# A change to a kernel

A Trainium2 kernel in raw Bass. Each change is traced through the code before it is run; then its result is given, and at the end why.

## The inputs

From the reference program:

~~~python
kernel_name = 'mk_gnn_preln_d2_gnn_r8_b9e438'
~~~

The reference program's inputs, by name, type and shape:

~~~text
x: float32 [6250, 128]
src: int32 [200000]
dst: int32 [200000]
edge_attr_64: float32 [200000, 64]
L0_gnn_W: float32 [128, 128]
L0_gnn_att: float32 [1, 4, 64]
L0_gnn_bias: float32 [128]
L1_gnn_W1: float32 [320, 256]
L1_gnn_b1: float32 [256]
L1_gnn_W2: float32 [256, 128]
L1_gnn_b2: float32 [128]
~~~

## The kernel

This version passes the check below. Parts that the changes do not touch are left out, as marked.

~~~python
from contextlib import ExitStack
import concourse.bass as bass
from concourse import mybir
F32 = mybir.dt.float32
BF16 = mybir.dt.bfloat16
I32 = mybir.dt.int32
ALU = mybir.AluOpType
ACT = mybir.ActivationFunctionType
X = mybir.AxisListType.X
P = 128
NODES, EDGES = 6250, 200000
D, HEADS, OC, ED, HID = 128, 4, 32, 64, 256
NB = -(-NODES // P)
NODES_P = NB * P
G = 8
GE = G * P
NG = -(-EDGES // GE)
EDGES_P = NG * GE
BLK = P // 2
NBK = NODES_P // BLK
NGS = -(-((EDGES + NBK * (P - 1)) // P) // (2 * G)) * 2
TILES = NGS * G
SLOTS = TILES * P
LAST = (EDGES - (NG - 1) * GE) // G
EPS = 1e-5
SLOPE = 0.2
F_KEY, F_LOW, F_DST, F_SD, F_IDX, REC = ED, ED + 1, ED + 2, ED + 3, ED + 7, ED + 8
FILL = 26
HF = HEADS + 1
HALF_ROW = 32
# ... lines 31 to 39 left out
def first(k, n=1):
    return isinstance(k, int) and k < n
def freed(eng, sem, k, per=1):
    if not first(k, 2):
        eng.wait_ge(sem, (k - 1) * per)
class Chain:
    def __init__(self, eng, sem):
        self.eng, self.sem, self.n = eng, sem, 0
# ... lines 48 to 51 left out
def row(ap, *dims):
    return ap.unsqueeze(1).to_broadcast(list(dims))
def col(ap, *dims):
    return ap.unsqueeze(len(dims) - 1).to_broadcast(list(dims))
def build(nc, x, src, dst, ea, W, att, bias, W1, b1, W2, b2, out):
    dram = lambda name, shape, dt: nc.dram_tensor(name, shape, dt).ap()
# ... lines 58 to 68 left out
    with ExitStack() as top:
        def sb(name, shape, dt, ctx=top):
            return ctx.enter_context(nc.sbuf_tensor(name, shape, dt))
        def pb(name, ctx, dt=F32):
            return ctx.enter_context(nc.psum_tensor(name, [P, 2048 // (4 if dt == F32 else 2)], dt))
        def sem(name):
            return top.enter_context(nc.semaphore(name))
        iota_i = sb("iota_i", [P, P], I32)
        part_i = sb("part_i", [P, 1], I32)
        iota = sb("iota", [P, P], F32)
# ... lines 79 to 85 left out
        in_half = sb("in_half", [P, 1], F32)
        blk = sb("blk", [HALF_ROW + 1, TILES], I32)
        wgt = sb("wgt", [P, HEADS, NB], F32)
        def normed_product(block, ctx, tag, xs, wx, ncol, ready, evacuate, follow=None):
# ... lines 90 to 100 left out
            def _(v):
                link = Chain(v, s_ch)
                ready(v)
                link(v.tensor_reduce(st[:, 0, :], xs[:, :, :], X, ALU.add))
                link(v.tensor_scalar(st[:, 1, :], st[:, 0, :], 1.0 / D, None, ALU.mult))
                link(v.tensor_tensor(cent[:, :, :], xs[:, :, :], col(st[:, 1, :], P, NB, D), ALU.subtract))
                link(v.tensor_tensor(sq[:, :, :], cent[:, :, :], cent[:, :, :], ALU.mult))
                link(v.tensor_reduce(st[:, 2, :], sq[:, :, :], X, ALU.add))
                v.tensor_scalar(st[:, 3, :], st[:, 2, :], 1.0 / D, EPS, ALU.mult, ALU.add).then_inc(s_var, 1)
                v.wait_ge(s_std, 1)
                link(v.reciprocal(st[:, 1, :], st[:, 0, :]))
                def normed(b, par):
                    freed(v, s_t, b)
                    v.tensor_scalar(hb[:, par, :], cent[:, bass.ds(b, 1), :].rearrange("p o d -> p (o d)"),
                                    st[:, 1, bass.ds(b, 1)], 0.0, ALU.mult, ALU.max).then_inc(s_h, 1)
                    if follow and not first(b):
                        follow(v, b - 1, 1 - par, s_ev)
                pairs(v, normed, NB)
                if follow:
                    follow(v, NB - 1, (NB - 1) % 2, s_ev)
            @block.tensor
            def _(pe):
                ready(pe)
                def product(b, par):
                    pe.wait_ge(s_h, b + 1)
                    freed(pe, s_hT, b)
                    pe.transpose(tp[par][:, 0:P], hb[:, par, :], ident[:, :]).then_inc(s_t, 1)
                    pe.wait_ge(s_hT, b + 1)
                    freed(pe, s_ev, b)
                    pe.matmul(mp[par][:, 0:ncol], hT[:, par, :], wx[:, 0:ncol], start=True, stop=True).then_inc(s_mm, 1)
                pairs(pe, product, NB)
            @block.scalar
            def _(act):
                act.wait_ge(s_var, 1)
                act.activation(st[:, 0, :], st[:, 3, :], ACT.Sqrt).then_inc(s_std, 1)
                def moved(b, par):
                    act.wait_ge(s_t, b + 1)
                    freed(act, s_mm, b)
                    act.activation(hT[:, par, :], tp[par][:, 0:P], ACT.Copy).then_inc(s_hT, 1)
                    act.wait_ge(s_mm, b + 1)
                    evacuate(act, b, par, mp[par], s_ev)
                pairs(act, moved, NB)
        with ExitStack() as edges:
# ... lines 144 to 155 left out
            with ExitStack() as ctx:
# ... lines 157 to 173 left out
                def _(sp):
                    sp.dma_start(xs[:, :, :], x.rearrange("(b p) d -> p b d", p=P)).then_inc(s_in, 16)
                    sp.dma_start(wx[:, 0:D], W).then_inc(s_in, 16)
                    sp.dma_start(attb[:, :, :, :].rearrange("p h s c -> p (h s c)"),
                                 att.rearrange("o h c -> o (h c)").to_broadcast([P, 2 * HEADS * OC])).then_inc(s_in, 16)
                    sp.dma_start(ints[:, 0, :, :], src_v).then_inc(s_int, 16)
                    sp.dma_start(dst_i[:, :, :], dst_v).then_inc(s_int, 16)
                    sp.wait_ge(s_pad, 2)
                    for k in range(8):
                        n = TILES * HF // 8
                        sp.dma_start(head_d[0:SLOTS, :].rearrange("(p c) f -> p (c f)", p=P)[:, k * n:(k + 1) * n],
                                     zero[:, :]).then_inc(s_fill, 16)
                    rows = rec_d.rearrange("(p k c) f -> k p (c f)", p=P, c=FILL)
                    with sp.Fori(0, TILES // FILL) as k:
                        sp.dma_start(rows[bass.ds(k, 1), :, :].rearrange("o p n -> (o p) n"),
                                     pad[:, :, :].rearrange("p c f -> p (c f)")).then_inc(s_fill, 16)
                    sp.wait_ge(s_low, 1)
                    sp.dma_start(low_src_v, low_src[:, :, :]).then_inc(s_lowst, 16)
                    sp.dma_start(low_dst_v, low_dst[:, :, :]).then_inc(s_lowst, 16)
                    sp.wait_ge(s_lowst, 32)
                    sp.wait_ge(s_fill, 16 * (8 + TILES // FILL))
                @block.gpsimd
                def _(pool):
                    pool.iota(iota_i[:, :], [[1, P]], base=0, channel_multiplier=0).then_inc(s_iota, 1)
                    pool.iota(part_i[:, :], [[0, 1]], base=0, channel_multiplier=1).then_inc(s_iota, 1)
                    pool.memset(ones[:, :], 1.0).then_inc(s_iota, 1)
                    pool.memset(pad[:, :, :], 0.0).then_inc(s_iota, 1)
                    pool.memset(zero[:, :], 0.0).then_inc(s_pad, 1)
                    pool.wait_ge(s_iota, 4)
                    pool.memset(pad[:, :, F_KEY:F_DST + 1], -1.0).then_inc(s_pad, 1)
# ... lines 204 to 237 left out
                def ready(eng):
                    eng.wait_ge(s_wx, 1)
                    eng.wait_ge(s_in, 48)
                def evacuate(act, b, par, ps, moved):
                    if not first(b, 2):
                        act.wait_ge(s_hs[par], (b - par) * 8)
                    act.activation(hrow[:, par, :], ps[:, 0:D], ACT.Copy).then_inc(s_hst, 1)
                    act.activation(head[:, bass.ds(b, 1), 0:HEADS].rearrange("p o h -> p (o h)"), ps[:, D:D + HEADS], ACT.Copy)
                    act.activation(tab_sd[:, :, bass.ds(b, 1)].rearrange("p h o -> p (h o)"),
                                   ps[:, D + HEADS:D + 2 * HEADS], ACT.Copy).then_inc(moved, 1)
                    act.wait_ge(s_hst, b + 1)
                    act.dma_start(h_d.rearrange("(b p) d -> b p d", p=P)[bass.ds(b, 1), :, :].rearrange("o p d -> (o p) d"),
# ... lines 250 to 252 left out
                def _(act):
                    act.wait_ge(s_hs[0], 16 * (NB - NB // 2))
                    act.wait_ge(s_hs[1], 16 * (NB // 2))
            with ExitStack() as ctx:
# ... lines 257 to 262 left out
                def _(v):
                    v.memset(cnt[:, :, :], 0.0).then_inc(s_cnt, 1)
                    def add(g, par):
                        v.wait_ge(s_hist, g + 1)
                        v.wait_ge(s_cnt, g + 1)
                        v.tensor_tensor(cnt[:, :, :].rearrange("p s a -> p (s a)"), cnt[:, :, :].rearrange("p s a -> p (s a)"),
                                        hist[par][:, 0:G * NB], ALU.add).then_inc(s_cnt, 1)
                    def onehot(g, par):
                        freed(v, s_hist, g)
                        v.tensor_tensor(oh_low[:, par, :, :], col(low_src[:, bass.ds(g, 1), :].rearrange("p o j -> p (o j)"), P, G, P),
                                        row(iota_b[:, :], P, G, P), ALU.is_equal)
                        v.tensor_tensor(oh_high[:, par, :, :], col(high_src[:, bass.ds(g, 1), :].rearrange("p o j -> p (o j)"), P, G, NB),
                                        row(iota_b[:, 0:NB], P, G, NB), ALU.is_equal).then_inc(s_oh, 1)
                        if not first(g):
                            add(g - 1, 1 - par)
                    pairs(v, onehot, NG)
                    add(NG - 1, (NG - 1) % 2)
                @block.tensor
                def _(pe):
                    def count(g, par):
                        pe.wait_ge(s_oh, g + 1)
                        if not first(g, 2):
                            pe.wait_ge(s_cnt, g)
                        for j in range(G):
                            mm = pe.matmul(hist[par][:, j * NB:(j + 1) * NB], oh_low[:, par, j, :], oh_high[:, par, j, :],
                                           start=True, stop=True)
                        mm.then_inc(s_hist, 1)
                    pairs(pe, count, NG)
            with ExitStack() as ctx:
# ... lines 292 to 297 left out
                last = sb("last", [P, 1], F32, ctx)
# ... lines 299 to 305 left out
                def _(pool):
                    pool.iota(tile_i[:, :], [[1, TILES]], base=0, channel_multiplier=0).then_inc(s_pi, 1)
                @block.vector
                def _(v):
# ... lines 310 to 338 left out
                    v.wait_ge(s_pi, 1)
                    v.tensor_scalar(tile_f[:, :], tile_i[:, :], last[:, 0:1], None, ALU.is_ge).then_inc(s_ge, 1)
                    v.wait_ge(s_bp, 1)
                    for k in range(4):
# ... lines 343 to 347 left out
                def _(pe):
                    pe.wait_ge(s_deg, 1)
                    pe.matmul(sums[:, 0:NB], above[:, :], deg[:, :], start=True, stop=True).then_inc(s_sum, 1)
                    for s in range(2):
                        pe.matmul(sums[:, (1 + s) * NB:(2 + s) * NB], halves[:, s, :], deg[:, :], start=True, stop=True
                                  ).then_inc(s_sum, 1)
                    pe.wait_ge(s_ge, 1)
                    for k in range(4):
                        mm = pe.matmul(bp[k][0:HALF_ROW + 1, 0:part4], ones[0:NBK, 0:HALF_ROW + 1], tile_f[0:NBK, k * part4:(k + 1) * part4],
                                       start=True, stop=True)
                    mm.then_inc(s_bp, 1)
            with ExitStack() as ctx:
                oh_low = sb("c_oh_low", [P, 2, G, P], BF16, ctx)
# ... lines 361 to 375 left out
                rec = sb("rec", [P, 2, G, REC], F32, ctx)
# ... lines 377 to 389 left out
                def _(sp):
                    def load(g, par):
                        if not first(g, 2):
                            sp.wait_ge(s_eq, g - 1)
                            sp.wait_ge(s_ohT, g - 1)
                        one = bass.ds(g, 1)
                        for to, of in ((src_row, src), (lsrc_row, low_src_d), (ldst_row, low_dst_d)):
                            sp.dma_start(to[:, par, :, :].rearrange("p q j -> p (q j)"),
                                         of.rearrange("(g e) -> g e", e=GE)[one, :].to_broadcast([P, GE])).then_inc(s_ld[par], 16)
                    pairs(sp, load, NG)
                @block.scalar
                def _(act):
                    def turned_onehots(g, par):
                        act.wait_ge(s_ld[par], (g - par) * 24 + 48)
                        if not first(g, 2):
                            act.wait_ge(s_sd, (g - 1) * 4)
                        for oh, low in ((ohT_src, lsrc_row), (ohT_dst, ldst_row)):
                            act.activation(oh[:, par, :, :], low[:, par, :, :], ACT.Abs, bias=minus_part[:, 0:1]
                                           ).then_inc(s_away, 1)
                        for k, oh in enumerate((ohT_src, ohT_dst)):
                            act.wait_ge(s_away, g * 2 + (k + 1))
                            ins = act.activation(oh[:, par, :, :], oh[:, par, :, :], ACT.Relu, bias=one_col[:, 0:1], scale=-1.0)
                        ins.then_inc(s_ohT, 1)
                    def load(g, par):
                        turned_onehots(g, par)
                        if not first(g, 2):
                            act.wait_ge(s_sc[par], (g - par) * (8 * G))
                        act.dma_start(rec[:, par, :, 0:ED], ea_v[bass.ds(g, 1), :, :, :].rearrange("o p j f -> (o p) j f")
                                      ).then_inc(s_ea[par], 16)
                    act.wait_ge(s_z, 1)
                    pairs(act, load, NG)
                @block.gpsimd
                def _(pool):
                    for a in range(NB):
                        pool.indirect_dma_start(head_d, bass.IndirectOffsetOnAxis(ap=head_i[:, a:a + 1], axis=0),
                                                head[:, a, :], None).then_inc(s_heads, 16)
                    def scatter(g, par):
                        pool.wait_ge(s_rec, g + 1)
                        pool.wait_ge(s_ea[par], (g - par) * 8 + 16)
                        pool.sem_inc(s_go, 1)
                        n = P if not isinstance(g, int) or g < NG - 1 else LAST
                        for j in range(G):
                            pool.indirect_dma_start(rec_d, bass.IndirectOffsetOnAxis(ap=place[0:n, par, j:j + 1], axis=0),
                                                    rec[0:n, par, j, :], None).then_inc(s_sc[par], 16)
                    scatter(0, 0)
                    scatter(1, 1)
                    with pool.Fori(1, NG // 2 - 1) as i:
                        scatter(i * 2, 0)
                        scatter(i * 2 + 1, 1)
                    scatter(NG - 2, 0)
                    scatter(NG - 1, 1)
                    pool.wait_ge(s_heads, 16 * NB)
                    pool.wait_ge(s_sc[0], 8 * G * NG)
                    pool.wait_ge(s_sc[1], 8 * G * NG)
                @block.vector
                def _(v):
                    v.tensor_scalar(minus_part[:, :], part[:, 0:1], -1.0, None, ALU.mult)
                    v.memset(one_col[:, :], 1.0)
                    v.memset(rec[:, :, :, :], 0.0).then_inc(s_z, 1)
                    def prepare(g, par):
                        one = bass.ds(g, 1)
# ... lines 451 to 453 left out
                        v.tensor_tensor(oh_high[:, par, :, :], col(tile(high_src), P, G, NB), row(iota_b[:, 0:NB], P, G, NB),
                                        ALU.is_equal).then_inc(s_oh, 1)
                        v.wait_ge(s_ld[par], (g - par) * 24 + 48)
                        v.tensor_tensor(oh_dst[:, par, :, :], col(tile(high_dst), P, G, NB), row(iota_b[:, 0:NB], P, G, NB), ALU.is_equal)
                        if not first(g):
# ... lines 459 to 517 left out
                def _(pe):
                    def look_up(g, par):
                        pe.wait_ge(s_oh, g + 1)
                        if not first(g, 2):
                            pe.wait_ge(s_tab, g - 1)
                        for j in range(G):
                            mm = pe.matmul(hist[par][:, j * NB:(j + 1) * NB], oh_low[:, par, j, :], oh_high[:, par, j, :],
                                           start=True, stop=True)
                        mm.then_inc(s_hist, 1)
                        pe.wait_ge(s_ohT, g + 1)
                        if not first(g):
                            pe.wait_ge(s_tab, g)
                        freed(pe, s_pick, g)
                        for j in range(G):
                            mm = pe.matmul(pos_ps[par][:, j * NB:(j + 1) * NB], ohT_src[:, par, :, j], cnt[:, j, :],
                                           start=True, stop=True)
                        mm.then_inc(s_pos, 1)
                        for q in range(4):
                            if not first(g):
                                pe.wait_ge(s_picksd, (g - 1) * 4 + (q + 1))
                            for k in range(2):
                                mm = pe.matmul(sd_ps[q][:, k * HEADS * NB:(k + 1) * HEADS * NB], ohT_dst[:, par, :, 2 * q + k],
                                               tab_sd[:, :, :].rearrange("p h a -> p (h a)"), start=True, stop=True)
                            mm.then_inc(s_sd, 1)
                    pairs(pe, look_up, NG)
        with ExitStack() as soft:
            S = TILES
# ... lines 545 to 548 left out
            with ExitStack() as ctx:
# ... lines 550 to 565 left out
                NSCAN = 5
# ... lines 567 to 569 left out
                def _(sp):
                    sp.dma_start(fld[:, :, :], recs[:, :, F_KEY:F_SD + HEADS]).then_inc(s_in, 16)
                    sp.dma_start(hd[:, :, :], head_d[0:SLOTS, :].rearrange("(p c) f -> p c f", p=P)).then_inc(s_in, 16)
                    sp.wait_ge(s_e0, 1)
                    sp.dma_start(edge[1:P, 0:1], recs[0:P - 1, S - 1, F_KEY:F_KEY + 1],
                                 allow_slow_non_contiguous=True).then_inc(s_in, 16)
                    sp.dma_start(edge[0:P - 1, 1:2], recs[1:P, 0, F_KEY:F_KEY + 1],
                                 allow_slow_non_contiguous=True).then_inc(s_in, 16)
                    sp.wait_ge(s_lr, 1)
                    sp.dma_start(low_row_d.rearrange("(p c) -> p c", p=P), lowrow[:, :]).then_inc(s_ls, 16)
                    sp.wait_ge(s_ls, 16)
                @block.tensor
                def _(pe):
                    for k in range(NSCAN):
                        pe.wait_ge(s_endr, k + 1)
                        pe.transpose(tps[0][0:HF, 0:P], ends[:, 0, :], ident[:, :])
                        pe.transpose(tps[1][0:HF, 0:P], ends[:, 1, :], ident[:, :]).then_inc(s_endt, 1)
                        pe.wait_ge(s_carr, k + 1)
                        pe.transpose(tps[2][:, 0:HF], carT[:, 1:P + 1], ident[0:HF, 0:HF]).then_inc(s_cart, 1)
                @block.scalar
                def _(act):
                    for n in range(2):
                        act.wait_ge(s_mr, n + 1)
                        if n == 0:
                            e = act.activation(al[:, :, :], al[:, :, :], ACT.Exp)
                        else:
                            e = act.activation(sc[:, :, :], sc[:, :, :], ACT.Exp, scale=-1.0)
                        e.then_inc(s_exp, 1)
                @block.vector
                def _(v):
# ... lines 600 to 616 left out
                    def segments(k, outs, datas, op, back):
# ... lines 618 to 624 left out
                        for c, o in enumerate(outs):
                            v.tensor_copy(ends[:, 0, c:c + 1], o[:, 0:1] if back else o[:, S - 1:S])
                        v.tensor_copy(ends[:, 1, :], full[:, d:d + 1].to_broadcast([P, HF])).then_inc(s_endr, 1)
                        v.wait_ge(s_endt, k + 1)
                        v.tensor_copy(endsT[:, 0, :], tps[0][0:HF, 0:P])
# ... lines 630 to 672 left out
            with ExitStack() as ctx:
# ... lines 674 to 681 left out
                def _(v):
                    def weigh(g, par):
                        tile = lambda a: a[:, bass.ds(g * G, G)]
                        freed(v, s_acc, g)
                        v.tensor_tensor(oh_high[:, par, :, :], col(tile(high_dst), P, G, NB), row(iota_b[:, 0:NB], P, G, NB),
                                        ALU.is_equal).then_inc(s_hi, 1)
                        v.tensor_tensor(oh_low[:, par, :, :], col(tile(low_dst), P, G, P), row(iota_b[:, :], P, G, P), ALU.is_equal)
                        v.wait_ge(s_hi, g + 1)
                        for h in range(HEADS):
                            ins = v.tensor_tensor(oh_w[:, par, :, h, :], oh_high[:, par, :, :],
                                                  col(al[:, h, bass.ds(g * G, G)], P, G, NB), ALU.mult)
                        ins.then_inc(s_w, 1)
                    pairs(v, weigh, NGS)
                    v.wait_ge(s_acc, NGS)
                    v.tensor_copy(wgt[:, :, :].rearrange("p h a -> p (h a)"), acc[:, 0:HEADS * NB]).then_inc(s_out, 1)
                @block.tensor
                def _(pe):
                    def gather(g, par):
                        pe.wait_ge(s_w, g + 1)
                        for j in range(G):
                            mm = pe.matmul(acc[:, 0:HEADS * NB], oh_low[:, par, j, :],
                                           oh_w[:, par, j, :, :].rearrange("p h a -> p (h a)"),
                                           start=first(g) and j == 0, stop=isinstance(g, int) and g == NGS - 1 and j == G - 1,
                                           skip_group_check=True)
                        mm.then_inc(s_acc, 1)
                    pairs(pe, gather, NGS)
        pw = sb("pw", [P, NBK, HID], F32)
        with ExitStack() as ctx:
# ... lines 710 to 716 left out
            with ExitStack() as c2:
# ... lines 718 to 720 left out
                def _(sp):
                    sp.dma_start(x2[:, :, :], x.rearrange("(b p) d -> p b d", p=P)).then_inc(s_in, 16)
                    sp.dma_start(hh[:, :, :], h_d.rearrange("(b p) d -> p b d", p=P)).then_inc(s_in, 16)
                    sp.dma_start(bias_b[:, :], bias.rearrange("(o f) -> o f", o=1).to_broadcast([P, D])).then_inc(s_in, 16)
                    sp.dma_start(b1_b[:, :], b1.rearrange("(o f) -> o f", o=1).to_broadcast([P, HID])).then_inc(s_in, 16)
                    sp.dma_start(b2_b[:, :], b2.rearrange("(o f) -> o f", o=1).to_broadcast([P, D])).then_inc(s_in, 16)
                    sp.dma_start(w1[:, :, :], W1[0:2 * D, :].rearrange("(s d) f -> d s f", s=2)).then_inc(s_in, 16)
                    sp.dma_start(pw[0:ED, :, :], W1[2 * D:2 * D + ED, :].unsqueeze(1).to_broadcast([ED, NBK, HID])).then_inc(s_w, 16)
                    sp.wait_ge(s_in, 96)
                @block.vector
                def _(v):
                    link = Chain(v, s_ch)
                    v.wait_ge(s_in, 96)
                    for h in range(HEADS):
                        sl = hh[:, :, h * OC:(h + 1) * OC]
                        ins = v.tensor_tensor(sl, sl, col(wgt[:, h, :], P, NB, OC), ALU.mult)
                    link(ins)
                    link(v.tensor_tensor(hh[:, :, :], hh[:, :, :], row(bias_b[:, :], P, NB, D), ALU.add))
                    v.tensor_tensor(x2[:, :, :], x2[:, :, :], hh[:, :, :], ALU.add).then_inc(s_x2, 1)
                    v.wait_ge(s_x2, 1)
            with ExitStack() as c3:
# ... lines 742 to 756 left out
                def _(sp):
                    sp.wait_ge(s_xb, NB)
                    sp.dma_start(x2_d.rearrange("(b p) d -> p b d", p=P), x2[:, :, :]).then_inc(s_xs, 16)
                    sp.wait_ge(s_xs, 16)
                    sp.wait_ge(s_w, 16)
                @block.vector
                def _(v):
                    link = Chain(v, s_nc)
                    link(v.tensor_reduce(st[:, 0, :], x2[:, :, :], X, ALU.add))
                    link(v.tensor_scalar(st[:, 1, :], st[:, 0, :], 1.0 / D, None, ALU.mult))
                    link(v.tensor_tensor(cent[:, :, :], x2[:, :, :], col(st[:, 1, :], P, NB, D), ALU.subtract))
                    link(v.tensor_tensor(sq[:, :, :], cent[:, :, :], cent[:, :, :], ALU.mult))
                    link(v.tensor_reduce(st[:, 2, :], sq[:, :, :], X, ALU.add))
                    v.tensor_scalar(st[:, 3, :], st[:, 2, :], 1.0 / D, EPS, ALU.mult, ALU.add).then_inc(s_var, 1)
                    v.wait_ge(s_std, 1)
                    link(v.reciprocal(st[:, 1, :], st[:, 0, :]))
                    def moved(b, par):
                        v.wait_ge(s_p, b + 1)
                        v.tensor_tensor(pw[ED:P, bass.ds(b * 2, 2), :], pp[par][ED:P, :].rearrange("p (s f) -> p s f", s=2),
                                        row(b1_b[ED:P, :], BLK, 2, HID), ALU.add).then_inc(s_pm, 1)
                    def normed(b, par):
                        freed(v, s_t, b)
                        v.tensor_scalar(hb[:, par, :], cent[:, bass.ds(b, 1), :].rearrange("p o d -> p (o d)"),
                                        st[:, 1, bass.ds(b, 1)], 0.0, ALU.mult, ALU.max).then_inc(s_h, 1)
                        xb = x2[:, bass.ds(b, 1), :].rearrange("p o d -> p (o d)")
                        v.scalar_tensor_tensor(out=xb, in0=b2_b[:, :], scalar=deg[:, bass.ds(b, 1)], in1=xb,
                                               op0=ALU.mult, op1=ALU.add).then_inc(s_xb, 1)
                        if not first(b):
                            moved(b - 1, 1 - par)
                    pairs(v, normed, NB)
                    moved(NB - 1, (NB - 1) % 2)
                @block.tensor
                def _(pe):
                    def product(b, par):
                        pe.wait_ge(s_h, b + 1)
                        freed(pe, s_hT, b)
                        pe.transpose(tp[par][:, 0:P], hb[:, par, :], ident[:, :]).then_inc(s_t, 1)
                        pe.wait_ge(s_hT, b + 1)
                        freed(pe, s_qm, b)
                        pe.matmul(qp[par][:, 0:HID], hT[:, par, :], w1[:, 1, :], start=True, stop=True).then_inc(s_q, 1)
                        freed(pe, s_pm, b)
                        for s in range(2):
                            mm = pe.matmul(pp[par][ED:P, s * HID:(s + 1) * HID], hT[:, par, s * BLK:(s + 1) * BLK], w1[:, 0, :],
                                           start=True, stop=True)
                        mm.then_inc(s_p, 1)
                    pairs(pe, product, NB)
                @block.scalar
                def _(act):
                    act.wait_ge(s_var, 1)
                    act.activation(st[:, 0, :], st[:, 3, :], ACT.Sqrt).then_inc(s_std, 1)
                    def moved(b, par):
                        act.wait_ge(s_t, b + 1)
                        freed(act, s_p, b)
                        act.activation(hT[:, par, :], tp[par][:, 0:P], ACT.Copy).then_inc(s_hT, 1)
                        act.wait_ge(s_q, b + 1)
                        if not first(b, 2):
                            act.wait_ge(s_qs[par], (b - par) * 8)
                        act.activation(qrow[:, par, :], qp[par][:, 0:HID], ACT.Copy).then_inc(s_qm, 1)
                        act.wait_ge(s_qm, b + 1)
                        act.dma_start(q_d.rearrange("(b p) d -> b p d", p=P)[bass.ds(b, 1), :, :].rearrange("o p d -> (o p) d"),
                                      qrow[:, par, :]).then_inc(s_qs[par], 16)
                    pairs(act, moved, NB)
                    act.wait_ge(s_qs[0], 16 * (NB - NB // 2))
                    act.wait_ge(s_qs[1], 16 * (NB // 2))
        agg = sb("agg", [P, NB, HID], F32)
        with ExitStack() as ctx:
            PG, LAG = G // 2, 2
            rec = sb("g_rec", [P, 2, G, REC], F32, ctx)
            lrow = sb("g_lrow", [P, 2, GE], BF16, ctx)
            mix = sb("g_mix", [P, 2, G, P], F32, ctx)
            oh = sb("g_oh", [P, 2, G, P], F32, ctx)
            qg = sb("g_q", [P, 2, G, HID], F32, ctx)
            hid = sb("g_hid", [P, PG, 2, HID], F32, ctx)
            tp = [pb(f"g_tp{k}", ctx) for k in range(2)]
            hp = [pb(f"g_hp{k}", ctx) for k in range(4)]
            ap = [pb(f"g_ap{k}", ctx) for k in range(2)]
            s_ld = [sem(f"g_loaded{k}") for k in range(2)]
            s_q = [[sem(f"g_gathered{k}_{u}") for u in range(PG)] for k in range(2)]
            s_oh, s_ohT, s_az = sem("g_onehot_ready"), sem("g_onehotT_ready"), sem("agg_zeroed")
            s_tp, s_eaT, s_hp, s_pre = sem("g_turned"), sem("g_eaT_ready"), sem("g_product"), sem("g_pre_ready")
            s_hid, s_ap, s_agg = sem("g_hidden_ready"), sem("g_tile_summed"), sem("g_added")
            s_go2, s_tb, s_lb = sem("gather_begun"), sem("g_turn_begun"), sem("g_load_begun")
            block = ctx.enter_context(nc.Block())
            @block.sync
            def _(sp):
                def load(g, par):
                    if not first(g, 2):
                        for u in range(PG):
                            sp.wait_ge(s_q[par][u], (g - par) * 16)
                        sp.sem_inc(s_lb, 1)
                        sp.wait_ge(s_oh, g - 1)
                        sp.wait_ge(s_ohT, g - 1)
                        sp.sem_inc(s_lb, 1)
                        sp.wait_ge(s_tp, (g - 1) * 2)
                    one = bass.ds(g, 1)
                    sp.dma_start(rec[:, par, :, :],
                                 rec_d.rearrange("(g j p) f -> g p j f", p=P, j=G)[one, :, :, :]
                                 .rearrange("o p j f -> (o p) j f")).then_inc(s_ld[par], 16)
                    sp.dma_start(lrow[ED:P, par, :], low_row_d.rearrange("(g e) -> g e", e=GE)[one, :]
                                 .to_broadcast([BLK, GE])).then_inc(s_ld[par], 16)
                pairs(sp, load, NGS)
            @block.gpsimd
            def _(pool):
                def gather(g, par):
                    pool.wait_ge(s_ld[par], (g - par) * 16 + 32)
                    pool.sem_inc(s_go2, 1)
                    for j in range(G):
                        if j % 2 == 0 and not first(g, 2):
                            pool.wait_ge(s_hid, (g - 2) * PG + (j // 2 + 1))
                            pool.sem_inc(s_go2, 1)
                        pool.indirect_dma_start(qg[:, par, j, :], None, q_d,
                                                bass.IndirectOffsetOnAxis(ap=rec[:, par, j, F_IDX:F_IDX + 1].bitcast(I32), axis=0)
                                                ).then_inc(s_q[par][j // 2], 16)
                pairs(pool, gather, NGS)
            @block.vector
            def _(v):
                v.memset(agg[:, :, :], 0.0).then_inc(s_az, 1)
                v.wait_ge(s_az, 1)
                def turned_onehot(g, par):
                    v.wait_ge(s_ld[par], (g - par) * 16 + 32)
                    if not first(g, 2):
                        v.wait_ge(s_hp, (g - 1) * PG)
                    v.tensor_scalar(mix[ED:P, par, :, :].rearrange("p j q -> p (j q)"), lrow[ED:P, par, :], in_half[ED:P, 0:1],
                                    None, ALU.is_equal).then_inc(s_ohT, 1)
                def onehot(g, par):
                    if not first(g, 2):
                        v.wait_ge(s_ap, (g - 1) * G)
                    v.tensor_tensor(oh[:, par, :, :], rec[:, par, :, F_LOW:F_LOW + 1].to_broadcast([P, G, P]),
                                    row(iota[:, :], P, G, P), ALU.is_equal).then_inc(s_oh, 1)
                def add(g, par, u):
                    v.wait_ge(s_q[par][u], (g - par) * 16 + 32)
                    v.wait_ge(s_hp, g * PG + (u + 1))
                    v.tensor_tensor(qg[:, par, 2 * u:2 * u + 2, :], hp[u][:, :].rearrange("p (k f) -> p k f", k=2),
                                    qg[:, par, 2 * u:2 * u + 2, :], ALU.add).then_inc(s_pre, 1)
                def collect(g, u, begin=False):
                    for k in range(2):
                        j = 2 * u + k
                        b = v.value_load(blk[HALF_ROW:HALF_ROW + 1, bass.ds(g * G + j, 1)], min_val=0, max_val=NB - 1)
                        v.wait_ge(s_ap, g * G + (j + 1))
                        if not (begin and j == 0):
                            v.wait_ge(s_agg, g * G + j)
                        to = agg[:, bass.ds(b, 1), :].rearrange("p o f -> p (o f)")
                        v.tensor_tensor(to, to, ap[k][:, 0:HID], ALU.add).then_inc(s_agg, 1)
                def group(g, par, last=False):
                    for u in range(PG):
                        add(g, par, u)
                        if u >= LAG + 1:
                            collect(g, u - LAG - 1, begin=first(g))
                        elif not first(g):
                            collect(g - 1, PG + u - LAG - 1)
                        if u == 0 and not last:
                            turned_onehot(g + 1, 1 - par)
                        if u == 2 and not last:
                            onehot(g + 1, 1 - par)
                turned_onehot(0, 0)
                onehot(0, 0)
                group(0, 0)
                group(1, 1)
                with v.Fori(1, NGS // 2 - 1) as i:
                    group(i * 2, 0)
                    group(i * 2 + 1, 1)
                group(NGS - 2, 0)
                group(NGS - 1, 1, last=True)
                for u in range(PG - LAG - 1, PG):
                    collect(NGS - 1, u)
            @block.scalar
            def _(act):
                def turned(g, par):
                    for k in range(2):
                        act.wait_ge(s_tp, g * 2 + (k + 1))
                        if k == 0 and not first(g, 2):
                            act.wait_ge(s_hp, (g - 1) * PG)
                        act.activation(mix[0:ED, par, 4 * k:4 * k + 4, :].rearrange("p j e -> p (j e)"),
                                       tp[k][0:ED, :], ACT.Copy).then_inc(s_eaT, 1)
                def group(g, par, last=False):
                    for u in range(PG):
                        if u == 2 and not last:
                            turned(g + 1, 1 - par)
                        if not first(g):
                            act.wait_ge(s_ap, (g - 1) * G + (2 * u + 2))
                        act.wait_ge(s_pre, g * PG + (u + 1))
                        act.activation(hid[:, u, :, :], qg[:, par, 2 * u:2 * u + 2, :], ACT.Relu).then_inc(s_hid, 1)
                turned(0, 0)
                group(0, 0)
                group(1, 1)
                with act.Fori(1, NGS // 2 - 1) as i:
                    group(i * 2, 0)
                    group(i * 2 + 1, 1)
                group(NGS - 2, 0)
                group(NGS - 1, 1, last=True)
            @block.tensor
            def _(pe):
                def turn(g, par):
                    pe.wait_ge(s_ld[par], (g - par) * 16 + 32)
                    for k in range(2):
                        if not first(g):
                            pe.wait_ge(s_eaT, g * 2 - 2 + (k + 1))
                        pe.sem_inc(s_tb, 1)
                        for j in range(4):
                            mm = pe.transpose(tp[k][0:ED, j * P:(j + 1) * P], rec[:, par, 4 * k + j, 0:ED], ident[:, :])
                        mm.then_inc(s_tp, 1)
                def blocks_of(g, u):
                    return [pe.value_load(blk[0:1, bass.ds(g * G + 2 * u + k, 1)], min_val=0, max_val=NBK - 1) for k in range(2)]
                def hidden(g, par, u, b):
                    if u == 0:
                        pe.wait_ge(s_ohT, g + 1)
                    if u % 2 == 0:
                        pe.wait_ge(s_eaT, g * 2 + (u // 2 + 1))
                    if not first(g):
                        pe.wait_ge(s_pre, (g - 1) * PG + (u + 1))
                    for k in range(2):
                        mm = pe.matmul(hp[u][:, k * HID:(k + 1) * HID], mix[:, par, 2 * u + k, :],
                                       pw[:, bass.ds(b[k], 1), :].rearrange("p o f -> p (o f)"), start=True, stop=True)
                    mm.then_inc(s_hp, 1)
                def summed(g, par, u, begin=False):
                    if u == 0:
                        pe.wait_ge(s_oh, g + 1)
                    pe.wait_ge(s_hid, g * PG + (u + 1))
                    for k in range(2):
                        j = 2 * u + k
                        if not (begin and j < 2):
                            pe.wait_ge(s_agg, g * G + (j - 1) if j >= 1 else g * G - 1)
                        pe.matmul(ap[k][:, 0:HID], oh[:, par, j, :], hid[:, u, k, :], start=True, stop=True).then_inc(s_ap, 1)
                def group(g, par, last=False):
                    b = blocks_of(g, 0)
                    for u in range(PG):
                        hidden(g, par, u, b)
                        if u < PG - 1:
                            b = blocks_of(g, u + 1)
                        if u >= LAG:
                            summed(g, par, u - LAG, begin=first(g))
                        elif not first(g):
                            summed(g - 1, 1 - par, PG + u - LAG)
                        if u == 1 and not last:
                            turn(g + 1, 1 - par)
                turn(0, 0)
                group(0, 0)
                group(1, 1)
                with pe.Fori(1, NGS // 2 - 1) as i:
                    group(i * 2, 0)
                    group(i * 2 + 1, 1)
                group(NGS - 2, 0)
                group(NGS - 1, 1, last=True)
                for u in range(PG - LAG, PG):
                    summed(NGS - 1, 1, u)
        with ExitStack() as ctx:
            DEEP = 2
            x2 = sb("x2_out", [P, NB, D], F32, ctx)
            w2 = sb("w2", [P, 2, D], F32, ctx)
            aT = sb("aT", [P, DEEP, 2, P], F32, ctx)
            tp = [pb(f"o_tp{k}", ctx) for k in range(DEEP)]
            op = [pb(f"o_op{k}", ctx) for k in range(4)]
            s_in, s_op, s_x, s_o = sem("o_inputs"), sem("o_product"), sem("o_row_ready"), sem("o_stored")
            s_t, s_aT = sem("o_turned"), sem("o_aT_ready")
            block = ctx.enter_context(nc.Block())
            full_b, half_b = NODES // P, NB // 2
            @block.sync
            def _(sp):
                sp.dma_start(w2[:, :, :], W2.rearrange("(s p) d -> p s d", p=P)).then_inc(s_in, 16)
                sp.dma_start(x2[:, :, :], x2_d.rearrange("(b p) d -> p b d", p=P)).then_inc(s_in, 16)
                sp.wait_ge(s_x, half_b)
                sp.dma_start(out[0:half_b * P, :].rearrange("(b p) d -> p b d", p=P), x2[:, 0:half_b, :]).then_inc(s_o, 16)
                sp.wait_ge(s_x, NB)
                sp.dma_start(out[half_b * P:full_b * P, :].rearrange("(b p) d -> p b d", p=P), x2[:, half_b:full_b, :]).then_inc(s_o, 16)
                sp.dma_start(out[full_b * P:NODES, :], x2[0:NODES - full_b * P, full_b, :]).then_inc(s_o, 16)
                sp.wait_ge(s_o, 48)
            @block.vector
            def _(v):
                v.wait_ge(s_in, 32)
                for b in range(NB):
                    v.wait_ge(s_op, b + 1)
                    v.tensor_tensor(x2[:, b, :], x2[:, b, :], op[b % 4][:, 0:D], ALU.add).then_inc(s_x, 1)
            @block.scalar
            def _(act):
                for b in range(NB):
                    act.wait_ge(s_t, b + 1)
                    if b >= DEEP:
                        act.wait_ge(s_op, b - DEEP + 1)
                    act.activation(aT[:, b % DEEP, :, :].rearrange("p s n -> p (s n)"), tp[b % DEEP][:, 0:2 * P], ACT.Copy
                                   ).then_inc(s_aT, 1)
            @block.tensor
            def _(pe):
                def turn(b):
                    if b >= DEEP:
                        pe.wait_ge(s_aT, b - DEEP + 1)
                    pe.sem_inc(s_tb, 1)
                    for s in range(2):
                        mm = pe.transpose(tp[b % DEEP][:, s * P:(s + 1) * P], agg[:, b, s * P:(s + 1) * P], ident[:, :])
                    mm.then_inc(s_t, 1)
                turn(0)
                pe.wait_ge(s_in, 32)
                for b in range(NB):
                    if b + 1 < NB:
                        turn(b + 1)
                    if b >= 4:
                        pe.wait_ge(s_x, b - 3)
                    pe.wait_ge(s_aT, b + 1)
                    for s in range(2):
                        mm = pe.matmul(op[b % 4][:, 0:D], aT[:, b % DEEP, s, :], w2[:, s, :], start=(s == 0), stop=(s == 1))
                    mm.then_inc(s_op, 1)
def kernel(x, src, dst, edge_attr_64, L0_gnn_W, L0_gnn_att, L0_gnn_bias, L1_gnn_W1, L1_gnn_b1, L1_gnn_W2, L1_gnn_b2):
    import numpy as np
# ... lines 1059 to 1070 left out
    args = [nc.dram_tensor(n, a.shape, mybir.dt.from_np(a.dtype), kind="ExternalInput").ap() for n, a in arrays.items()]
    out = nc.dram_tensor("out", (NODES, D), F32, kind="ExternalOutput").ap()
# ... lines 1073 to 1076 left out
~~~

## The check

Each version is built for the chip and then run in the instruction-level simulator with its race detector on. The run must end, and the outputs must be finite and agree with the reference within bounds. A version can fail by a data race, a semaphore race, a deadlock, NaN or inf, wrong values, a read of memory that it has not written, or a refusal by the build. The simulator fills memory that was never written with NaN and refuses most reads of bytes that still belong to an earlier tile. The race detector takes semaphore waits and drains, with what follows from them, as order. Queue order serves between TensorE's matmuls and transposes, except in the row-tile case below; on another engine it does not order a compute instruction's write after an earlier compute instruction's read, whatever the distance. It also counts as data races, when nothing orders them, two engines on one PSUM bank and 32-partition quadrant, reads included; two matmuls from different row tiles of one tiling mode into one bank and quadrant; and two Pool instructions in which different Q7 cores both read or both write the same 16 partitions, the cores being counted from each operand's start partition. A wait on an engine's compute instruction covers its earlier compute instructions. Most reads of SBUF or PSUM bytes last written under another tensor's name are refused, padding included.

## Change 1, to the kernel above

~~~diff
--- before.py
+++ after.py
@@ -820,7 +820,7 @@
                     act.wait_ge(s_qs[1], 16 * (NB // 2))
         agg = sb("agg", [P, NB, HID], F32)
         with ExitStack() as ctx:
-            PG, LAG = G // 2, 2
+            PG, HG = G // 2, G // 2
             rec = sb("g_rec", [P, 2, G, REC], F32, ctx)
             lrow = sb("g_lrow", [P, 2, GE], BF16, ctx)
             mix = sb("g_mix", [P, 2, G, P], F32, ctx)
@@ -844,9 +844,8 @@
                         for u in range(PG):
                             sp.wait_ge(s_q[par][u], (g - par) * 16)
                         sp.sem_inc(s_lb, 1)
-                        sp.wait_ge(s_oh, g - 1)
-                        sp.wait_ge(s_ohT, g - 1)
-                        sp.sem_inc(s_lb, 1)
+                        sp.wait_ge(s_oh, (g - 1) * 2)
+                        sp.wait_ge(s_ohT, (g - 1) * 2)
                         sp.wait_ge(s_tp, (g - 1) * 2)
                     one = bass.ds(g, 1)
                     sp.dma_start(rec[:, par, :, :],
@@ -872,44 +871,46 @@
             def _(v):
                 v.memset(agg[:, :, :], 0.0).then_inc(s_az, 1)
                 v.wait_ge(s_az, 1)
-                def turned_onehot(g, par):
-                    v.wait_ge(s_ld[par], (g - par) * 16 + 32)
-                    if not first(g, 2):
-                        v.wait_ge(s_hp, (g - 1) * PG)
-                    v.tensor_scalar(mix[ED:P, par, :, :].rearrange("p j q -> p (j q)"), lrow[ED:P, par, :], in_half[ED:P, 0:1],
-                                    None, ALU.is_equal).then_inc(s_ohT, 1)
-                def onehot(g, par):
-                    if not first(g, 2):
-                        v.wait_ge(s_ap, (g - 1) * G)
-                    v.tensor_tensor(oh[:, par, :, :], rec[:, par, :, F_LOW:F_LOW + 1].to_broadcast([P, G, P]),
-                                    row(iota[:, :], P, G, P), ALU.is_equal).then_inc(s_oh, 1)
+                def turned_onehot(g, par, half):
+                    if half == 0:
+                        v.wait_ge(s_ld[par], (g - par) * 16 + 32)
+                    cols = slice(half * HG * P, (half + 1) * HG * P)
+                    v.tensor_scalar(mix[ED:P, par, half * HG:(half + 1) * HG, :].rearrange("p j q -> p (j q)"),
+                                    lrow[ED:P, par, cols], in_half[ED:P, 0:1], None, ALU.is_equal).then_inc(s_ohT, 1)
+                def onehot(g, par, half):
+                    js = slice(half * HG, (half + 1) * HG)
+                    v.tensor_tensor(oh[:, par, js, :], rec[:, par, js, F_LOW:F_LOW + 1].to_broadcast([P, HG, P]),
+                                    row(iota[:, :], P, HG, P), ALU.is_equal).then_inc(s_oh, 1)
                 def add(g, par, u):
                     v.wait_ge(s_q[par][u], (g - par) * 16 + 32)
                     v.wait_ge(s_hp, g * PG + (u + 1))
                     v.tensor_tensor(qg[:, par, 2 * u:2 * u + 2, :], hp[u][:, :].rearrange("p (k f) -> p k f", k=2),
                                     qg[:, par, 2 * u:2 * u + 2, :], ALU.add).then_inc(s_pre, 1)
-                def collect(g, u, begin=False):
-                    for k in range(2):
-                        j = 2 * u + k
-                        b = v.value_load(blk[HALF_ROW:HALF_ROW + 1, bass.ds(g * G + j, 1)], min_val=0, max_val=NB - 1)
-                        v.wait_ge(s_ap, g * G + (j + 1))
-                        if not (begin and j == 0):
-                            v.wait_ge(s_agg, g * G + j)
-                        to = agg[:, bass.ds(b, 1), :].rearrange("p o f -> p (o f)")
-                        v.tensor_tensor(to, to, ap[k][:, 0:HID], ALU.add).then_inc(s_agg, 1)
+                def node_block(g, j):
+                    return v.value_load(blk[HALF_ROW:HALF_ROW + 1, bass.ds(g * G + j, 1)], min_val=0, max_val=NB - 1)
+                def collect(g, j, b):
+                    v.wait_ge(s_ap, g * G + (j + 1))
+                    if not (first(g) and j == 0):
+                        v.wait_ge(s_agg, g * G + j)
+                    to = agg[:, bass.ds(b, 1), :].rearrange("p o f -> p (o f)")
+                    v.tensor_tensor(to, to, ap[j // 2 % 2][:, j % 2 * HID:(j % 2 + 1) * HID], ALU.add).then_inc(s_agg, 1)
                 def group(g, par, last=False):
                     for u in range(PG):
                         add(g, par, u)
-                        if u >= LAG + 1:
-                            collect(g, u - LAG - 1, begin=first(g))
-                        elif not first(g):
-                            collect(g - 1, PG + u - LAG - 1)
-                        if u == 0 and not last:
-                            turned_onehot(g + 1, 1 - par)
-                        if u == 2 and not last:
-                            onehot(g + 1, 1 - par)
-                turned_onehot(0, 0)
-                onehot(0, 0)
+                        sums = [(g, j) if j >= 0 else (g - 1, G + j) for j in (2 * u - 5, 2 * u - 4) if j >= 0 or not first(g)]
+                        bs = [node_block(*at) for at in sums]
+                        if len(sums) == 2:
+                            collect(*sums[0], bs[0])
+                        if not last:
+                            if u < 2:
+                                turned_onehot(g + 1, 1 - par, u)
+                            else:
+                                onehot(g + 1, 1 - par, u - 2)
+                        if sums:
+                            collect(*sums[-1], bs[-1])
+                for half in range(2):
+                    turned_onehot(0, 0, half)
+                    onehot(0, 0, half)
                 group(0, 0)
                 group(1, 1)
                 with v.Fori(1, NGS // 2 - 1) as i:
@@ -917,26 +918,26 @@
                     group(i * 2 + 1, 1)
                 group(NGS - 2, 0)
                 group(NGS - 1, 1, last=True)
-                for u in range(PG - LAG - 1, PG):
-                    collect(NGS - 1, u)
+                for j in range(3, G):
+                    collect(NGS - 1, j, node_block(NGS - 1, j))
             @block.scalar
             def _(act):
-                def turned(g, par):
-                    for k in range(2):
-                        act.wait_ge(s_tp, g * 2 + (k + 1))
-                        if k == 0 and not first(g, 2):
-                            act.wait_ge(s_hp, (g - 1) * PG)
-                        act.activation(mix[0:ED, par, 4 * k:4 * k + 4, :].rearrange("p j e -> p (j e)"),
-                                       tp[k][0:ED, :], ACT.Copy).then_inc(s_eaT, 1)
+                def turned(g, par, k):
+                    act.wait_ge(s_tp, g * 2 + (k + 1))
+                    if k == 0 and not first(g, 2):
+                        act.wait_ge(s_hp, (g - 1) * PG)
+                    act.activation(mix[0:ED, par, HG * k:HG * (k + 1), :].rearrange("p j e -> p (j e)"),
+                                   tp[k][0:ED, :], ACT.Copy).then_inc(s_eaT, 1)
                 def group(g, par, last=False):
                     for u in range(PG):
-                        if u == 2 and not last:
-                            turned(g + 1, 1 - par)
                         if not first(g):
                             act.wait_ge(s_ap, (g - 1) * G + (2 * u + 2))
                         act.wait_ge(s_pre, g * PG + (u + 1))
                         act.activation(hid[:, u, :, :], qg[:, par, 2 * u:2 * u + 2, :], ACT.Relu).then_inc(s_hid, 1)
-                turned(0, 0)
+                        if u >= 2 and not last:
+                            turned(g + 1, 1 - par, u - 2)
+                turned(0, 0, 0)
+                turned(0, 0, 1)
                 group(0, 0)
                 group(1, 1)
                 with act.Fori(1, NGS // 2 - 1) as i:
@@ -958,9 +959,8 @@
                 def blocks_of(g, u):
                     return [pe.value_load(blk[0:1, bass.ds(g * G + 2 * u + k, 1)], min_val=0, max_val=NBK - 1) for k in range(2)]
                 def hidden(g, par, u, b):
-                    if u == 0:
-                        pe.wait_ge(s_ohT, g + 1)
                     if u % 2 == 0:
+                        pe.wait_ge(s_ohT, g * 2 + (u // 2 + 1))
                         pe.wait_ge(s_eaT, g * 2 + (u // 2 + 1))
                     if not first(g):
                         pe.wait_ge(s_pre, (g - 1) * PG + (u + 1))
@@ -969,24 +969,21 @@
                                        pw[:, bass.ds(b[k], 1), :].rearrange("p o f -> p (o f)"), start=True, stop=True)
                     mm.then_inc(s_hp, 1)
                 def summed(g, par, u, begin=False):
-                    if u == 0:
-                        pe.wait_ge(s_oh, g + 1)
+                    if u % 2 == 0:
+                        pe.wait_ge(s_oh, g * 2 + (u // 2 + 1))
+                    if not (begin and u < 2):
+                        pe.wait_ge(s_agg, g * G + 2 * (u - 1) if u >= 1 else g * G - 2)
                     pe.wait_ge(s_hid, g * PG + (u + 1))
                     for k in range(2):
-                        j = 2 * u + k
-                        if not (begin and j < 2):
-                            pe.wait_ge(s_agg, g * G + (j - 1) if j >= 1 else g * G - 1)
-                        pe.matmul(ap[k][:, 0:HID], oh[:, par, j, :], hid[:, u, k, :], start=True, stop=True).then_inc(s_ap, 1)
+                        pe.matmul(ap[u % 2][:, k * HID:(k + 1) * HID], oh[:, par, 2 * u + k, :], hid[:, u, k, :],
+                                  start=True, stop=True).then_inc(s_ap, 1)
                 def group(g, par, last=False):
-                    b = blocks_of(g, 0)
                     for u in range(PG):
-                        hidden(g, par, u, b)
-                        if u < PG - 1:
-                            b = blocks_of(g, u + 1)
-                        if u >= LAG:
-                            summed(g, par, u - LAG, begin=first(g))
+                        if u == PG - 1:
+                            summed(g, par, 0, begin=first(g))
                         elif not first(g):
-                            summed(g - 1, 1 - par, PG + u - LAG)
+                            summed(g - 1, 1 - par, u + 1, begin=first(g - 1))
+                        hidden(g, par, u, blocks_of(g, u))
                         if u == 1 and not last:
                             turn(g + 1, 1 - par)
                 turn(0, 0)
@@ -997,7 +994,7 @@
                     group(i * 2 + 1, 1)
                 group(NGS - 2, 0)
                 group(NGS - 1, 1, last=True)
-                for u in range(PG - LAG, PG):
+                for u in range(1, PG):
                     summed(NGS - 1, 1, u)
         with ExitStack() as ctx:
             DEEP = 2
~~~

### Trace

1. Hunks (G=8, PG=HG=4, NGS=204).
- a. `LAG` is replaced by `HG`.
- b. SP `load`: `s_oh` and `s_ohT` waits become `(g-1)*2`; one `sem_inc(s_lb)` goes.
- c. DVE: `turned_onehot` and `onehot` are split in halves (`mix[ED:P]`, `oh`); the waits on `s_hp` and `s_ap` in them are removed. `collect` works per tile and reads `ap[j//2%2][:, j%2*HID:...]`. The order in `group` is new.
- d. DVE tail: `collect` for j=3..7.
- e. ACT: `turned` is split by k and issued after the Relu of u=2,3.
- f. PE `hidden`: `s_ohT` wait per half.
- g. PE `summed`: `s_oh` wait per half, one `s_agg` wait, both matmuls into `ap[u%2]`. `summed` now precedes `hidden`.
- h. PE tail: `summed` for u=1..3.

`pairs` is left out; it is unchanged by this diff.

2. Streams. H=hidden, S=summed, A=add, C=collect, R=Relu.
- PE group g: S(g-1,1) H(g,0) S(g-1,2) H(g,1) turn(g+1) S(g-1,3) H(g,2) S(g,0) H(g,3).
- DVE `sums` uses j in (2u-5, 2u-4): u=0 gives (g-1,3),(g-1,4); u=1 gives (g-1,5),(g-1,6); u=2 gives (g-1,7),(g,0); u=3 gives (g,1),(g,2).
- For g=0, u=2 gives only (0,0), collected once by `sums[-1]`. The collects run in global order n=8g+j, and the tail finishes 3..7, so `s_agg >= g*G+j` counts correctly.

3. The `ap` banks. Each `ap` tile is [P,512] fp32, one 2 KiB bank. S(g,u) issues two matmuls into `ap[u % 2][:, k * HID:(k + 1) * HID]`, each with `.then_inc(s_ap, 1)`. Tile j=2u is k=0 (columns 0:256) and j=2u+1 is k=1 (columns 256:512), over all 128 partitions of the same bank. `collect` reads `ap[j // 2 % 2]`, column half `j % 2`, so the addresses match the writer. Each matmul has start and stop set and nothing accumulates; the second start clears bits, not data.

4. Is the read of an even tile ordered after the odd tile's matmul into the same bank? C(g,j) has `v.wait_ge(s_ap, g * G + (j + 1))`.
- For C(0,0) that is `s_ap >= 1`, met when the k=0 matmul of S(0,0) completes.
- The k=1 matmul is the next PE instruction, with no wait before it, and raises `s_ap` to 2.
- DVE instructions before C(0,0) are A(0,2), which waits `s_hp >= 3` (H(0,2), issued before S(0,0)), then `onehot(1,1,0)`, which has no wait left, then the value load. None of these covers the k=1 matmul.
- So the DVE read of `ap[0][:, 0:256]` is unordered with the PE write of `ap[0][:, 256:512]`: two engines, one bank, all four quadrants.
- The Trainium skill, "PSUM — Partial Sum Buffer", states that two engines on one bank and quadrant collide even at disjoint columns. The check counts this as a data race.
- In the passing code the two tiles of a pair went to `ap[0]` and `ap[1]`, so `s_ap >= j+1` covered the only write of that bank.

5. Do other even tiles have the same gap?
- C(0,2) waits `s_ap >= 3`, the k=0 matmul of S(0,1). Before it on DVE are A(0,3) (`s_hp >= 4`, H(0,3), ahead of S(0,1)) and C(0,1) (`s_ap >= 2`). The matmul that makes 4 is uncovered.
- Middle trip g=100: C(99,4) waits 797. It follows A(100,0), with `s_hp >= 401`; H(100,0) precedes S(99,2) on PE. The matmul that makes 798 is uncovered.
- Tail: C(203,4) and C(203,6) have the same form.

Every even tile carries the conflict. Odd tiles wait for the second matmul and are clean.

6. Bank reuse by PE. S(g,u) overwrites the bank of the pair two back, tiles up to 8g+2u-3, which needs `s_agg >= 8g+2u-2`. The line gives `g*G + 2*(u-1)` for u>=1 and `g*G-2` for u=0, the same value. It is skipped only for S(0,0) and S(0,1): `begin=first(g - 1)` holds at g=1, with u<2 only for u=1. S(0,2) waits for 2. This reuse is ordered.

7. Removed wait `s_hp >= (g-1)*PG` in `turned_onehot`. The write of `mix[ED:P]` for group g+1 must follow H(g-1,*), that is `s_hp >= 4g`. It is issued after A(g,0), which waits `s_hp >= 4g+1`. That wait closes it.

8. Removed wait `s_ap >= (g-1)*G` in `onehot`.
- Half 0 for g+1 overwrites `oh` tiles 0..3 of group g-1. It comes after C(g-1,7), which waits `s_ap >= 8g` and covers all of S(g-1,*). Half 1 comes later still.
- At g=0 parity 1 has no earlier reader.
- The `rec` load is awaited in `turned_onehot(g+1, ..., 0)` earlier on the same engine. In the prologue, `turned_onehot(0,0,0)` precedes `onehot(0,0,0)`.

9. Counts on `s_oh`, `s_ohT`, `s_eaT`. Each now rises 2 per group, in half order.
- H(g,0) waits 2g+1 and H(g,2) waits 2g+2, matching tiles 0..3 and 4..7.
- S(g,0) and S(g,2) wait the same way on `s_oh`.
- SP load(g) waits `2(g-1)`, both halves of group g-2, before overwriting `rec` and `lrow`.
- `s_lb` is never waited on in the printed lines.
- `turned(g,par,1)` follows k=0 on ACT, which holds the `s_hp` wait.

10. Deadlock?
- S(g-1,1) needs `s_agg >= 8g-8`: C(g-2,7), done in DVE group g-1, u=2. It also needs R(g-1,1), whose `s_ap >= 8(g-2)+4` and A(g-1,1) are earlier.
- H(g,0) needs `turned(g,0)`, issued after R(g-1,2). That Relu needs A(g-1,2) and S(g-2,2), both earlier. A(g-1,2) follows C(g-2,6), which needs S(g-2,3), issued before H(g-1,2).
- S(g-1,2) needs `s_agg >= 8g-6`: C(g-1,1), after A(g-1,3), needing S(g-1,0).
- S(g-1,3) needs C(g-1,3), after A(g,0), which needs H(g,0), already issued.
- S(g,0) needs C(g-1,5), after A(g,1), and `onehot(g,1)` from the previous group.
- H(g,2) needs `turned(g,1)`, after R(g-1,3), which needs A(g-1,3); A(g-1,3) follows C(g-1,0), and S(g-1,0) precedes H(g-1,3).
- turn(g+1) needs load(g+1), which waits on `s_oh >= 2g` and the gathers of g-1, all earlier, and on `turned(g,1)`, also earlier.

No cycle appears.

11. Build. No buffer grows; output slices stay within 512 columns of one bank. In PE `group` inside `Fori`, `first(g - 1)` sees a register expression and returns False, and `first(g)` in `collect` behaves alike. DVE holds two loaded values at a time; the Trainium skill does not say what register limit applies. The operands keep their engines and memories.

12. Weighing. The waits removed in steps 7 and 8 are covered, the counts agree, and no deadlock or illegal operand shows. The bank conflict of steps 4 and 5 does not depend on the schedule: no semaphore orders the k=1 matmul of `summed` against the `collect` read of the even tile in the same bank. It should be met first at C(0,0) against the second matmul of S(0,0) on `g_ap0`. The forecast is a data race by PSUM bank conflict.

Verdict before the run: it fails with a data race (chance of passing: 4 in 100).

### Result

The version failed with a data race.

~~~text
PsumBankConflict: PSUM bank conflict (core 0): DVE READ(g_ap0) and the earlier PE WRITE(g_ap0) both use PSUM bank 6, partitions 0-31, and nothing orders them: the earlier instruction is PE instruction #8276 and engine DVE is only synchronized with PE instructions through #8275.
Prior Instruction I-4028 :  PE Matmult out=[dt.float32@g_ap0_set+256:[[512, 128], [1, 256]]] in=[dt.float32@g_hid_set+256:[[2048, 128], [1, 256]], dt.float32@g_oh_set+128:[[2048, 128], [1, 128]]] start_tensor_calc=True stop_tensor_calc=True tile_size=(128, 128) tile_position=(0, 0)  update:S[g_tile_summed]++1
Current Instruction I-2618 : DVE TensorTensor out=[dt.float32@agg_set:R[DVE_tmp_2623][[12544, 128], [1, 256]]] in=[dt.float32@agg_set:R[DVE_tmp_2623][[12544, 128], [1, 256]], dt.float32@g_ap0_set:[[512, 128], [1, 256]]] op=AluOpType.add  update:S[g_added]++1
~~~

## Trying a fix

Steps 3 to 5 found this fault. The message's DVE READ(g_ap0) is the even-tile read in `collect`. The PE WRITE(g_ap0) at `g_ap0_set+256`, PE instruction #8276, is the k=1 matmul. DVE is synchronized only through #8275. The count must cover both matmuls for every even tile.

~~~diff
--- before.py
+++ after.py
@@ -890,5 +890,5 @@
                     return v.value_load(blk[HALF_ROW:HALF_ROW + 1, bass.ds(g * G + j, 1)], min_val=0, max_val=NB - 1)
                 def collect(g, j, b):
-                    v.wait_ge(s_ap, g * G + (j + 1))
+                    v.wait_ge(s_ap, g * G + (j // 2 * 2 + 2))
                     if not (first(g) and j == 0):
                         v.wait_ge(s_agg, g * G + j)
~~~

Tiles 2u and 2u+1 now both wait for 8g+2u+2, the second matmul of their pair, in groups, loop and tail alike. That matmul follows the first without a wait between them, so the larger count adds no cycle. Bank reuse stays guarded by `s_agg`, and counts at odd tiles are unchanged. The remaining risk is a fault that the early stop hid, such as one in loads or register use; the recounted waits make that unlikely. Chance of passing: 90 in 100.

The patched version passed the check.

The run confirms that raising the even-tile count in `collect` clears the conflict and that no other fault of the checked kinds shows; the patched version was not run on a chip. The patch cures the fault: at an even tile the count rises by one, and at odd tiles it is unchanged. It gives up only the overlap of an even tile's add with its pair's second matmul, which a shared bank forbids anyway.

## Why change 1 failed

The rule that decides the case is in the Trainium skill, "PSUM — Partial Sum Buffer": two engines must not use one bank and quadrant at once, even at disjoint columns. Before the change `ap[k]` gave each tile of a pair its own bank, so the same wait sufficed. A chip could be harmed too where the two accesses overlap in time, since that page reports error 1004 and mostly wrong data for colliding readers (not run).

The trace in hindsight. Step 4 decided it. Step 1's `NGS=204` is false: (200000 + 98*127)//128 is 1659, which rounds up to 104 blocks of 16, so `NGS` is 208 and the tail tiles of step 5 are C(207,4) and C(207,6). Step 10 names `onehot(g,1)` for S(g,0), but if the 1 stands for the half, that is too late a one: the wait `s_oh >= 2g+1` is met by half 0. Step 4 puts the value load after `onehot(1,1,0)`; in `group` the line `bs = [node_block(*at) for at in sums]` comes before the `onehot` call. None of these slips touches the verdict. The patched version leaves the waits of steps 7 and 8 removed and keeps the bank-reuse wait of step 6, the counts of step 9 and the order of step 10, which bears out for the check what those steps conclude. Step 11 left the register limit open; the patched version built and ran, which settles it for this kernel. Step 1 noted that `pairs` is left out; the verdict did not rest on it.

To carry over. When a change packs two matmul outputs into one PSUM bank, check that each VectorE or ScalarE access to that bank is ordered, before or after, against every matmul into the same bank and quadrant, not only against the one that wrote its own columns.
